# A change to a kernel

A Trainium2 kernel in raw Bass. Each change is traced through the code before it is run; then its result is given, and at the end why.

## The inputs

From the reference program:

~~~python
kernel_name = 'mk_flamingo_gated_d2_seqx_r8_3fe86b'
~~~

The reference program's inputs, by name, type and shape:

~~~text
x: float32 [16, 128, 256]
ctx_2048: float32 [16, 128, 256]
itok_BxS_0_1023: int32 [16, 128]
g_xattn: float32 [2]
g_ffn: float32 [2]
L0_xattn_ssm_kernel: float32 [16, 256]
L0_xattn_D: float32 [16]
L0_ffn_Wr: float32 [16, 256]
L0_ffn_bias: float32 [16]
L0_ffn_Wg: float32 [16, 256, 128]
L0_ffn_Wu: float32 [16, 256, 128]
L0_ffn_Wd: float32 [16, 128, 256]
L0_ffn_sWg: float32 [256, 128]
L0_ffn_sWu: float32 [256, 128]
L0_ffn_sWd: float32 [128, 256]
L1_xattn_W_kvc: float32 [256, 64]
L1_xattn_W_dq: float32 [256, 96]
L1_xattn_W_uq: float32 [96, 2048]
L1_xattn_W_qr: float32 [96, 1024]
L1_xattn_W_uk: float32 [64, 2048]
L1_xattn_W_kr: float32 [64, 64]
L1_xattn_W_uv: float32 [64, 2048]
L1_xattn_W_o: float32 [2048, 256]
L1_ffn_w1: float32 [682, 256]
L1_ffn_w3: float32 [682, 256]
L1_ffn_w2: float32 [256, 682]
~~~

## The kernel

This version passes the check below. Parts that the changes do not touch are left out, as marked.

~~~python
import concourse.bass as bass
from concourse import mybir
from contextlib import ExitStack
B, S, D = 16, 128, 256
NT = 16
DK = D // 128
E, I = 16, 128
NH0, HD0 = 16, 8
NB = 47
H, HD, KVC, QC, R = 16, 128, 64, 96, 64
HID = 682
NC = (HID + 127) // 128
# ... lines 13 to 18 left out
LOOKBACK = 8
SCALE = 1.0 / (HD + R) ** 0.5
C_ID, C_COS, C_SIN, C_K4 = 0, 128, 256, 384
# ... lines 22 to 28 stand in the diff
    ALU = mybir.AluOpType
    ACT = mybir.ActivationFunctionType
    AX = mybir.AxisListType.X
# ... lines 32 to 34 left out
    with ctx:
        def sb(name, shape, dt=f32):
            return ctx.enter_context(nc.sbuf_tensor(name, shape, dt))
        def sem(name):
            return ctx.enter_context(nc.semaphore(name))
        cf = sb("cf", [128, NCF])
        cb = sb("cb", [128, 256], bf16)
        ident, cosT, sinT = cf[:, C_ID:C_ID + 128], cf[:, C_COS:C_COS + 128], cf[:, C_SIN:C_SIN + 128]
# ... lines 43 to 45 left out
        X = sb("X", [128, NT, D])
        XN = sb("XN", [128, NT, D])
        CT = sb("CT", [128, DK, NT, 128])
# ... lines 49 to 53 left out
        sWdn = sb("sWdn", [128, D])
# ... lines 55 to 57 left out
        tg = sb("tg", [128, 4])
        WN = sb("WN", [QC, H // 2, 2, KVC])
        WRA = WE[0:QC, 9216:10240].rearrange("p (m a c) -> p m a c", m=H // 2, a=2)
        WRB = WE[0:QC, 10240:11264].rearrange("p (m a c) -> p m a c", m=H // 2, a=2)
        R2 = sb("R2", [128, 1536])
        CW = sb("CW", [128, H // 2, D])
        Wk2 = sb("Wk2", [128, DK, 2, KVC])
        Wkr2 = sb("Wkr2", [KVC, 2, 2, R])
        Wdqs = sb("Wdqs", [128, DK, QC])
        st = sb("st", [128, NT, 6])
# ... lines 68 to 77 stand in the diff
        wcB = sb("wcB", [128, 2, B])
        eid = sb("eid", [128, NB], i32)
        segi = sb("segi", [128, B], i32)
        segf = sb("segf", [128, B])
        AR = sb("AR", [128, 15872])
        def ar(lo, n):
            return AR[:, lo:lo + n]
# ... lines 85 to 89 left out
        K01 = ar(0, 2048).rearrange("p (b s) -> p b s", b=B)
        K10 = ar(2048, 2048).rearrange("p (b s) -> p b s", b=B)
        KVr = ar(4096, 1024).rearrange("p (b c) -> p b c", b=B)
        maskb = ar(5120, 1024).bitcast(bf16).rearrange("p (b k) -> p b k", b=B)
        RT = ar(6144, 2048)
        SG = 8192
        uqT = ar(SG, H * QC).rearrange("p (h c) -> p h c", h=H)
# ... lines 97 to 111 stand in the diff
        ra = WE[:, 6144:7168].rearrange("p (u n) -> p u n", u=2)
        rbm = WE[:, 7168:8192].rearrange("p (u n) -> p u n", u=2)
# ... lines 114 to 120 stand in the diff
        qc = [XNf[0:QC, 2048 + 512 * i:2560 + 512 * i] for i in range(2)]
        w1f = ar(SG, DK * HID).rearrange("p (k n) -> p k n", k=DK)
        w3f = ar(SG + DK * HID, DK * HID).rearrange("p (k n) -> p k n", k=DK)
# ... lines 124 to 134 left out
        x3n = XNf[:, 3072:4096].rearrange("p (b d) -> p b d", b=4)
# ... lines 136 to 149 stand in the diff
        class Signals:
# ... lines 151 to 163 left out
        s.yg3 = sem("yg3")
# ... lines 165 to 182 stand in the diff
        s.w_ffn = sem("w_ffn")
# ... lines 184 to 195 left out
        s.xn2_T = sem("xn2_T")
# ... lines 197 to 210 stand in the diff
        s.silu = sem("silu")
        s.y_sb = sem("y_sb")
# ... lines 213 to 215 left out
        s.qc_sb = sem("qc_sb")
# ... lines 217 to 222 stand in the diff
        s.exp_done = sem("exp_done")
# ... lines 224 to 240 left out
        s.prod_raw = sem("prod_raw")
# ... lines 242 to 260 stand in the diff
        s.rope_mul = sem("rope_mul")
        s.res3 = sem("res3")
# ... lines 263 to 268 stand in the diff
        s.scale_sb = sem("scale_sb")
        s.xn4 = sem("xn4")
# ... lines 271 to 280 stand in the diff
        s.rstd4 = sem("rstd4")
# ... lines 282 to 287 stand in the diff
        ctx_in = [s.ctx0, s.ctx1, s.ctx2, s.ctx3]
# ... lines 289 to 292 left out
        def _(sp):
            sp.dma_start(cf[:, :], constf).then_inc(s.const, 16)
            for c in range(4):
                for j in range(HD0):
                    src = x.rearrange("b (h j) d -> j b h d", j=HD0)[j]
                    sp.dma_start(X[j * B:(j + 1) * B, 4 * c:4 * c + 4, :], src[:, 4 * c:4 * c + 4, :]).then_inc(x_in[c], 16)
            for dst, src in ((rb[:, :], rbias.unsqueeze(0).to_broadcast([128, E])),
# ... lines 300 to 303 left out
                sp.dma_start(dst, src).then_inc(s.shared_w, 16)
            for k in range(DK):
                for c, w in ((0, Wg), (1, Wu)):
# ... lines 307 to 317 stand in the diff
                for z in range(2):
# ... lines 319 to 324 stand in the diff
            for c in range(4):
                sp.wait_ge(s.sh_res, c + 1)
                for j in range(HD0):
                    dst = Xm.rearrange("b (h j) d -> j b h d", j=HD0)[j]
# ... lines 329 to 341 stand in the diff
                sp.dma_start(WRA[:, :, a, :], src).then_inc(s.qr_w, 16)
                for z in range(2):
                    sp.dma_start(WRB[:, :, a, z * 32:z * 32 + 32], src[:, :, (1 - z) * 32:(1 - z) * 32 + 32]).then_inc(s.qr_w, 16)
            sp.wait_ge(s.res2, B)
            sp.dma_start(w1f, w1T.rearrange("(k p) n -> p k n", p=128)).then_inc(s.w_ffn, 16)
            sp.dma_start(w3f, w3T.rearrange("(k p) n -> p k n", p=128)).then_inc(s.w_ffn, 16)
            sp.wait_ge(s.w_abs, 1)
            sp.dma_start(w2f[:, 0:NC - 1, :], w2T[0:(NC - 1) * 128, :].rearrange("(c p) d -> p c d", p=128)).then_inc(s.w_ffn, 16)
            sp.dma_start(w2f[0:HID - (NC - 1) * 128, NC - 1, :], w2T[(NC - 1) * 128:HID, :]).then_inc(s.w_ffn, 16)
            for b in range(B):
                sp.wait_ge(s.yout, b + 1)
                sp.dma_start(out[b], X[:, b, :]).then_inc(s.out_dma, 16)
            sp.wait_ge(s.out_dma, B * 16)
        @block.scalar
        def _(act):
# ... lines 357 to 371 left out
            nc.scalar.activation(tg[:, :], gt[:, :], ACT.Tanh).then_inc(s.tg_ready, 1)
            for u in range(NT // 2):
                act.wait_ge(s.ctx_xp, u + 1)
                nc.scalar.activation(CT[:, :, 2 * u:2 * u + 2, :],
                                     bank(2 * (u % 2)).rearrange("p (t k n) -> p k t n", t=2, k=DK), ACT.Copy).then_inc(s.ctx_T, 1)
            for u in range(NT // 2):
                act.wait_ge(s.xn2_xp, u + 1)
                nc.scalar.activation(QT[:, :, 2 * u:2 * u + 2, :],
                                     bank(u % 4).rearrange("p (t k n) -> p k t n", t=2, k=DK), ACT.Copy).then_inc(s.xn2_T, 1)
            act.wait_ge(s.max_sub, 1)
            L = RT[:, 0:256]
# ... lines 383 to 411 stand in the diff
                    if n >= 2:
                        act.wait_ge(s.gu_ready, n - 1)
                    nc.scalar.activation(xgT[:, n % 2, :, :], bank(n % 2)[:, 0:256].rearrange("p (k t) -> p k t", k=DK),
                                         ACT.Copy).then_inc(s.xg_T, 1)
                m = n - 1
                if 0 <= m < NB:
# ... lines 418 to 420 left out
                    nc.scalar.activation(sg[:, m % 2, :], bank(2 + m % 2)[:, 0:I], ACT.Silu).then_inc(s.silu, 1)
                m = n - 4
                if m >= 0:
                    act.wait_ge(s.y_sb, m + 1)
                    act.dma_start(YG[m * 128:(m + 1) * 128, :], yb[:, m % 4, :]).then_inc(yg_out[m % 4], 16)
            def latent(g, c):
                if c < 2:
                    act.wait_ge(s.xn3_xp, 2 * g + c + 1)
                    nc.scalar.activation(xbT[:, :, c * 256:(c + 1) * 256], bank(4).rearrange("p (k n) -> p k n", k=DK),
                                         ACT.Copy).then_inc(s.xn3_T, 1)
                else:
                    act.wait_ge(s.qc_ready, g + 1)
                    nc.scalar.activation(qc[g % 2], bank(4)[0:QC, :], ACT.Copy).then_inc(s.qc_sb, 1)
            def q_nope(u):
                act.wait_ge(s.proj_n, u + 1)
                if u >= 2:
# ... lines 437 to 442 stand in the diff
            q_nope(1)
# ... lines 444 to 499 left out
        def _(pe):
            mm = nc.tensor.matmul
            tr = nc.tensor.transpose
# ... lines 503 to 553 left out
            for u in range(NT // 2 + 2):
                if u < NT // 2:
                    pe.wait_ge(s.xn2, 2 * u + 2)
                    if u >= 4:
                        pe.wait_ge(s.xn2_T, u - 3)
# ... lines 559 to 562 left out
                if u >= 2:
                    pe.wait_ge(s.xn2_T, u - 1)
                    for t in range(2 * u - 4, 2 * u - 2):
# ... lines 566 to 583 stand in the diff
                for c in range(2):
# ... lines 585 to 588 left out
                if g == 1:
# ... lines 590 to 644 stand in the diff
                    pe.wait_ge(xg_in[n % 4], 16 * (n // 4 + 1))
# ... lines 646 to 649 left out
                    ins.then_inc(s.xg_xp, 1)
# ... lines 651 to 674 left out
            def latent(g, c):
                if c < 2:
                    pe.wait_ge(s.xn3, 4 * g + 2 * c + 2)
                    if g or c:
                        pe.wait_ge(s.rope_mul, rope_seen(g, c))
                    if c:
                        pe.wait_ge(s.xn3_T, 2 * g + c)
                    elif g:
                        pe.wait_ge(s.qc_ready, g)
                    for b in range(2):
                        for k in range(DK):
                            ins = tr(bank(4)[:, k * 256 + b * 128:k * 256 + (b + 1) * 128], xb[:, 2 * c + b, k * 128:(k + 1) * 128], ident)
                    ins.then_inc(s.xn3_xp, 1)
                else:
                    pe.wait_ge(s.xn3_T, 2 * g + 2)
                    if g:
                        pe.wait_ge(s.rope_mul, rope_seen(g, c))
                    for k in range(DK):
                        ins = mm(bank(4)[0:QC, :], Wdqs[:, k, :], xbT[:, k, :], start=(k == 0), stop=(k == DK - 1))
                    ins.then_inc(s.qc_ready, 1)
# ... lines 695 to 732 left out
            def out_piece(i, b3):
                g, b, half = i // 8, i % 8 // 2, i % 2
                pe.wait_ge(s.ot_ready, 8 * (g + 1))
                for m in range(H // 2):
# ... lines 737 to 747 stand in the diff
                g, m = u // 8, u % 8
# ... lines 749 to 830 left out
            down(3)
# ... lines 832 to 842 stand in the diff
                nc.gpsimd.tensor_scalar(rstd[:, lo:lo + n], mv[:, lo:lo + n, 1], LN_EPS, None, ALU.add).then_inc(s.pool, 1)
                done[0] += 1
                pool.wait_ge(s.pool, done[0])
                tt(rstd[:, lo:lo + n], rstd[:, lo:lo + n], mhalf[:, lo:lo + n], ALU.pow).then_inc(signal, 1)
# ... lines 847 to 861 left out
            for h in range(NT):
# ... lines 863 to 875 stand in the diff
            def gather(b):
                if b >= 4:
                    pool.wait_ge(s.res2, b - 3)
                for q in range(2):
                    pool.indirect_dma_start(out=gb[:, b % 4, q, :], out_offset=None, in_=YG,
                                            in_offset=bass.IndirectOffsetOnAxis(ap=slotB[:, q, b:b + 1], axis=0)).then_inc(gat[b % 4], 16)
            for b in range(4):
                gather(b)
            for b in range(4):
                rsqrt(b, 1, s.ln3_stats, b + 1, s.rstd3)
            for u in range(32):
                pool.wait_ge(s.rope_mul, u + 1)
                if u >= 2:
                    pool.wait_ge(s.s_ready, u - 1)
                tt(Q[64:128, u % 2, 0, :], ra[64:128, u % 2, :], rbm[64:128, u % 2, :], ALU.add).then_inc(s.q_r, 1)
                pool.wait_ge(s.q_r, 2 * u + 1)
                tt(Q[0:64, u % 2, 1, :], ra[0:64, u % 2, :], rbm[0:64, u % 2, :], ALU.add).then_inc(s.q_r, 1)
                pool.wait_ge(s.q_r, 2 * u + 2)
                v = u - 2
# ... lines 895 to 902 stand in the diff
                m = min(128, HID - c * 128)
# ... lines 904 to 908 left out
        def _(dve):
            tt = nc.vector.tensor_tensor
            ts = nc.vector.tensor_scalar
            stt = nc.vector.scalar_tensor_tensor
            red = nc.vector.tensor_reduce
            steps = [0]
            def link(ins):
                steps[0] += 1
                ins.then_inc(s.dve, 1)
                dve.wait_ge(s.dve, steps[0])
# ... lines 919 to 948 left out
            for h in range(NT + 2):
# ... lines 950 to 975 left out
                if 0 <= t < NT:
                    dve.wait_ge(s.rstd2, t + 1)
                    normalise(t, XN[:, t, :]).then_inc(s.xn2, 1)
            dve.wait_ge(s.lg_ready, 1)
            dve.wait_ge(s.shared_w, 5 * 16)
            tt(L, bank(4)[:, 0:256].rearrange("p (t e) -> p t e", t=NT), rb[:, :].unsqueeze(1).to_broadcast([128, NT, E]),
               ALU.add).then_inc(s.lg_sb, 1)
            dve.wait_ge(s.lg_sb, 1)
            def ob(ap):
                return ap.unsqueeze(2).to_broadcast([128, 16, 16])
# ... lines 986 to 991 stand in the diff
            link(red(s16, L, AX, ALU.add))
            link(nc.vector.reciprocal(s16, s16))
            link(tt(L, L, ob(s16), ALU.mult))
            top = R2[:, 0:128].rearrange("p (t v) -> p t v", t=NT)
            idx = R2[:, 128:256].bitcast(u32).rearrange("p (t v) -> p t v", t=NT)
# ... lines 997 to 1002 stand in the diff
            idf = R2[:, 256:288].rearrange("p (v t) -> p v t", v=2)
            link(nc.vector.tensor_copy(idf.rearrange("p v t -> p t v"), idx[:, :, 0:2]))
            oh = RT[:, 256:768].rearrange("p (v t e) -> p v t e", v=2, t=NT)
            for v in range(2):
                ins = tt(oh[:, v], ob(idf[:, v, :]), mb(cf[:, C_IOTA:C_IOTA + 16]), ALU.is_equal)
# ... lines 1008 to 1013 stand in the diff
            link(ts(m16, m16, tg[:, 2:3], None, ALU.mult))
# ... lines 1015 to 1017 left out
            dve.wait_ge(s.counts, 1)
# ... lines 1019 to 1031 left out
            tt(Rb[:, 0:NT, :], rank, Rb[:, 0:NT, :], ALU.add).then_inc(s.cnt_read, 1)
            dve.wait_ge(s.cnt_read, 1)
            slf = R2[:, 288:320].rearrange("p (v t) -> p v t", v=2)
            for v in range(2):
# ... lines 1036 to 1041 stand in the diff
                         cf[:, C_J:C_J + HD0].unsqueeze(1).to_broadcast([128, NT, HD0]), ALU.mult)
            ins.then_inc(s.spread, 1)
            dve.wait_ge(s.spread, 1)
            tb = R2[:, 0:NB * E].rearrange("p (n e) -> p n e", e=E)
            ef = R2[:, 768:768 + NB]
            link(tt(tb, en_.unsqueeze(1).to_broadcast([128, NB, E]), cf[:, C_BLK:C_BLK + NB].unsqueeze(2).to_broadcast([128, NB, E]), ALU.is_le))
            link(red(ef, tb, AX, ALU.add))
# ... lines 1049 to 1070 stand in the diff
            for c in range(2):
                d = R2[:, 0:1024].rearrange("p (b k) -> p b k", b=8)
                link(tt(d, cf[:, C_K4:C_K4 + 128].unsqueeze(1).to_broadcast([128, 8, 128]),
                        segf[:, 8 * c:8 * c + 8].unsqueeze(2).to_broadcast([128, 8, 128]), ALU.subtract))
# ... lines 1075 to 1092 stand in the diff
                    if n >= 2:
                        dve.wait_ge(s.h_xp, n - 1)
                    tt(hh[:, n % 2, :], sg[:, n % 2, :], bank(2 + n % 2)[:, I:2 * I], ALU.mult).then_inc(s.h_ready, 1)
                m = n - 1
                if 0 <= m < NB:
# ... lines 1098 to 1100 left out
                    nc.vector.tensor_copy(hT[:, m % 2, :], bank(4 + m % 2)[:, 0:I]).then_inc(s.h_T, 1)
# ... lines 1102 to 1134 left out
            def scales():
                dve.wait_ge(s.scale_r, 1)
                ts(sc, bank(4)[:, 0:3], 1.0 / (HID * D), None, ALU.mult).then_inc(s.scale_sb, 1)
# ... lines 1138 to 1141 left out
            def ternary(i):
                w, q, n = ((w1f, w1q, DK * HID), (w3f, w3q, DK * HID), (w2f, w2q, NC * D))[i]
                w, q = w.rearrange("p k n -> p (k n)"), q.rearrange("p k n -> p (k n)")
                low = wtmp[:, 0:n]
# ... lines 1146 to 1151 stand in the diff
                row(b)
            rope(0)
            rope(1)
            for u in range(33):
                if 0 <= u - 1 < 24 and (u - 1) % 8 < 4:
                    row(4 * ((u - 1) // 8 + 1) + (u - 1) % 8)
                if u < 32:
# ... lines 1159 to 1162 left out
                    ts(nm[:, u % 2, :], mx[:, u % 2, :], -SCALE, None, ALU.mult).then_inc(s.max_ready, 1)
# ... lines 1164 to 1235 left out
def _constants():
    import numpy as np
    p = np.arange(128)
    cf = np.zeros((128, NCF), np.float32)
# ... lines 1240 to 1248 left out
    cf[:, C_IOTA:C_IOTA + 16] = np.arange(16)
    cf[:, C_BLK:C_BLK + NB] = np.arange(NB)
# ... lines 1251 to 1256 stand in the diff
           L1_xattn_W_uq, L1_xattn_W_qr, L1_xattn_W_uk, L1_xattn_W_kr, L1_xattn_W_uv, L1_xattn_W_o,
# ... lines 1258 to 1268 left out
    cf = _constants()
# ... lines 1270 to 1287 left out
~~~

## The check

Each version is built for the chip and then run in the instruction-level simulator with its race detector on. The run must end, and the outputs must be finite and agree with the reference within bounds. A version can fail by a data race, a semaphore race, a deadlock, NaN or inf, wrong values, a read of memory that it has not written, or a refusal by the build. The simulator fills memory that was never written with NaN and refuses most reads of bytes that still belong to an earlier tile.

## Change 1, to the kernel above

~~~diff
--- before.py
+++ after.py
@@ -22,7 +22,8 @@
 C_TRI, C_THR, C_IOTA, C_BLK, C_UP = 512, 768, 784, 800, 800 + NB
 C_J = C_UP + 128
 C_B = C_J + HD0
-NCF = C_B + B
+C_P = C_B + B
+NCF = C_P + 1
 def flamingo_kernel(nc, x, ctxd, segT, gates, ssm, ssmD, WrT, rbias, Wg, Wu, Wd, sWg, sWu, sWd,
                     Wkvc, Wdq, WuqT, Wqr, WukT, Wkr, WuvT, Wo, w1T, w3T, w2T, constf, out):
     f32, bf16, i32, u32 = mybir.dt.float32, mybir.dt.bfloat16, mybir.dt.int32, mybir.dt.uint32
@@ -68,10 +69,11 @@
         mv = sb("mv", [128, NT, 2])
         rstd = sb("rstd", [128, NT])
         mhalf = sb("mhalf", [128, NT])
-        zero = sb("zero", [128, D])
+        tok = sb("tok", [128, NB], i32)
         zk = sb("zk", [NH0, 384])
         dsb = sb("dsb", [NH0, 1])
         small = sb("small", [128, 64])
+        small2 = sb("small2", [128, 128])
         wc = sb("wc", [128, 2, NT])
         slot = sb("slot", [128, 2, NT], i32)
         slotB = sb("slotB", [128, 2, B], i32)
@@ -97,15 +99,22 @@
         ukT = ar(SG + 1536, H * KVC).rearrange("p (h c) -> p h c", h=H)
         uvT = ar(SG + 2560, H * KVC).rearrange("p (h c) -> p h c", h=H)
         wo = ar(SG + 3584, H * D).rearrange("p (h d) -> p h d", h=H)
-        xg = ar(SG, 4 * D).rearrange("p (u d) -> p u d", u=4)
-        xgT = ar(SG + 1024, 2 * D).rearrange("p (u k t) -> p u k t", u=2, k=DK)
-        sg = ar(SG + 1536, 2 * I).rearrange("p (u d) -> p u d", u=2)
-        hh = ar(SG + 1792, 2 * I).rearrange("p (u d) -> p u d", u=2)
-        hT = ar(SG + 2048, 2 * I).rearrange("p (u d) -> p u d", u=2)
-        yb = ar(SG + 2304, 4 * D).rearrange("p (u d) -> p u d", u=4)
-        gb = ar(SG + 3328, 8 * D).rearrange("p (u s d) -> p u s d", u=4, s=2)
+        XNf = XN[:, :, :].rearrange("p t d -> p (t d)")
+        xg = XNf[:, 0:1024].rearrange("p (u d) -> p u d", u=4)
+        xgT = XNf[:, 1024:1536].rearrange("p (u k t) -> p u k t", u=2, k=DK)
+        sg = XNf[:, 1536:1792].rearrange("p (u d) -> p u d", u=2)
+        hh = XNf[:, 1792:2048].rearrange("p (u d) -> p u d", u=2)
+        hT = XNf[:, 2048:2304].rearrange("p (u d) -> p u d", u=2)
+        yb = XNf[:, 2304:3328].rearrange("p (u d) -> p u d", u=4)
+        gb = RT.rearrange("p (u s d) -> p u s d", u=4, s=2)
+        place = ar(0, 2048).bitcast(bf16).rearrange("p (v t n) -> p v t n", v=2, t=NT)
+        shs = ar(2048, 2048).rearrange("p (u n) -> p u n", u=4)
+        blkT = ar(4096, 16 * NB).bitcast(bf16).rearrange("p (v t n) -> p v t n", v=2, t=NT)
+        blkP = ar(4096 + 16 * NB, 16 * NB).bitcast(bf16).rearrange("p (v t n) -> p v t n", v=2, t=NT)
+        blk1 = RT[:, 1024:1024 + 16 * NB].bitcast(bf16).rearrange("p (v t n) -> p v t n", v=2, t=NT)
+        posf = small2[:, 0:32].rearrange("p (v t) -> p v t", v=2)
+        blkf = small2[:, 32:64].rearrange("p (v t) -> p v t", v=2)
         SP4 = R2[:, 1024:1536].rearrange("p (v n) -> p v n", v=4)
-        shs = RT[:, 1024:2048].rearrange("p (u n) -> p u n", u=2)
         Q = WE[:, 0:2048].rearrange("p (u h n) -> p u h n", u=2, h=2)
         P = WE[:, 2048:4096].rearrange("p (u i k) -> p u i k", u=2, i=8)
         PT = WE[:, 4096:6144].rearrange("p (u i k) -> p u i k", u=2, i=8)
@@ -114,7 +123,6 @@
         O = WE[:, 8192:9216].rearrange("p (u b h c) -> p u b h c", u=2, b=4, h=2)
         CTf = CT[:, :, :, :].rearrange("p k t n -> p (k t n)")
         QTf = QT[:, :, :, :].rearrange("p k t n -> p (k t n)")
-        XNf = XN[:, :, :].rearrange("p t d -> p (t d)")
         OT = [v.rearrange("p (m b q) -> p m b q", m=H // 2, b=4) for v in (CTf, QTf)]
         xb = XNf[:, 0:1024].rearrange("p (b d) -> p b d", b=4)
         xbT = XNf[:, 1024:2048].rearrange("p (k n) -> p k n", k=DK)
@@ -136,14 +144,14 @@
         xp = [[XNf[:, 1024 * i + 512 * j:1024 * i + 512 * (j + 1)].bitcast(f16).rearrange("p (k n) -> p k n", k=DK)
                for j in range(2)] for i in range(2)]
         wtmp = XNf[:, 0:1536]
-        rs = RT[:, 0:16].rearrange("p (u i) -> p u i", u=2)
-        nm = RT[:, 16:32].rearrange("p (u i) -> p u i", u=2)
-        mx = RT[:, 32:48].rearrange("p (u i) -> p u i", u=2)
-        ri = RT[:, 48:64].rearrange("p (u i) -> p u i", u=2)
+        rs = R2[:, 0:16].rearrange("p (u i) -> p u i", u=2)
+        nm = R2[:, 16:32].rearrange("p (u i) -> p u i", u=2)
+        mx = R2[:, 32:48].rearrange("p (u i) -> p u i", u=2)
+        ri = R2[:, 48:64].rearrange("p (u i) -> p u i", u=2)
         PSt = ctx.enter_context(nc.psum_tensor("PS", [128, 8, 512], f32))
         def bank(k, n=1):
             return PSt[:, k, :] if n == 1 else PSt[:, k:k + n, :]
-        XG = nc.dram_tensor("XG", [NB * 128, D], f32, kind="Internal").ap()
+        Xn = nc.dram_tensor("Xn", [NT * 128, D], f32, kind="Internal").ap()
         YG = nc.dram_tensor("YG", [NB * 128, D], f32, kind="Internal").ap()
         Z = nc.dram_tensor("Z", [NH0, 384], f32, kind="Internal").ap()
         Xm = nc.dram_tensor("Xm", [B, S, D], f32, kind="Internal").ap()
@@ -165,18 +173,14 @@
         s.const = sem("const")
         s.shared_w = sem("shared_w")
         s.moe_w = sem("moe_w")
-        s.memsets = sem("memsets")
-        s.zinit = sem("zinit")
         s.ab_w = sem("ab_w")
         s.seg = sem("seg")
+        s.xn2 = sem("xn2")
+        s.xn_out = sem("xn_out")
         s.out_ready = sem("out_ready")
         s.sh_res = sem("sh_res")
         s.xm_out = sem("xm_out")
         s.xin = sem("xin")
-        s.scat = sem("scat")
-        s.cw_ready = sem("cw_ready")
-        s.ab_ready = sem("ab_ready")
-        s.xg_xp = sem("xg_xp")
         s.y_blk = sem("y_blk")
         s.qr_w = sem("qr_w")
         s.res2 = sem("res2")
@@ -197,14 +201,8 @@
         s.max_sub = sem("max_sub")
         s.exp_r = sem("exp_r")
         s.sh_up = sem("sh_up")
-        s.sh_h = sem("sh_h")
         s.sh_silu = sem("sh_silu")
-        s.ab_sb = sem("ab_sb")
-        s.cw_sb = sem("cw_sb")
-        s.kc_ready = sem("kc_ready")
-        s.kc_sb = sem("kc_sb")
-        s.kt_ready = sem("kt_ready")
-        s.kt_sb = sem("kt_sb")
+        s.xg_xp = sem("xg_xp")
         s.gu_ready = sem("gu_ready")
         s.xg_T = sem("xg_T")
         s.h_ready = sem("h_ready")
@@ -217,6 +215,14 @@
         s.proj_n = sem("proj_n")
         s.s_ready = sem("s_ready")
         s.q_n = sem("q_n")
+        s.kc_ready = sem("kc_ready")
+        s.kc_sb = sem("kc_sb")
+        s.ab_ready = sem("ab_ready")
+        s.ab_sb = sem("ab_sb")
+        s.cw_ready = sem("cw_ready")
+        s.cw_sb = sem("cw_sb")
+        s.kt_ready = sem("kt_ready")
+        s.kt_sb = sem("kt_sb")
         s.max_ready = sem("max_ready")
         s.p_xp = sem("p_xp")
         s.o_ready = sem("o_ready")
@@ -242,19 +248,19 @@
         s.y_ready = sem("y_ready")
         s.prod_ready = sem("prod_ready")
         s.ln2_stats = sem("ln2_stats")
-        s.xn2 = sem("xn2")
         s.lg_ready = sem("lg_ready")
+        s.sh_h = sem("sh_h")
+        s.onehot = sem("onehot")
+        s.counts = sem("counts")
+        s.places = sem("places")
+        s.tok_ps = sem("tok_ps")
         s.lg_sb = sem("lg_sb")
         s.sh_dn = sem("sh_dn")
-        s.onehot = sem("onehot")
-        s.counts = sem("counts")
+        s.spread = sem("spread")
         s.cnt_read = sem("cnt_read")
-        s.spread = sem("spread")
         s.spread_ps = sem("spread_ps")
+        s.slots = sem("slots")
         s.slotsB = sem("slotsB")
-        s.kr_mul = sem("kr_mul")
-        s.kr_ready = sem("kr_ready")
-        s.slots = sem("slots")
         s.h_T = sem("h_T")
         s.h_xp = sem("h_xp")
         s.xn3 = sem("xn3")
@@ -263,6 +269,8 @@
         s.proj = sem("proj")
         s.q_r = sem("q_r")
         s.pt_d = sem("pt_d")
+        s.kr_mul = sem("kr_mul")
+        s.kr_ready = sem("kr_ready")
         s.mask = sem("mask")
         s.kr_sb = sem("kr_sb")
         s.scale_r = sem("scale_r")
@@ -271,10 +279,12 @@
         s.split_lo = sem("split_lo")
         s.g_lo = sem("g_lo")
         s.ternary = sem("ternary")
+        s.memsets = sem("memsets")
         s.pool = sem("pool")
         s.ln1_stats = sem("ln1_stats")
         s.rstd1 = sem("rstd1")
         s.rstd2 = sem("rstd2")
+        s.tokens = sem("tokens")
         s.ln3_stats = sem("ln3_stats")
         s.rstd3 = sem("rstd3")
         s.d_stats = sem("d_stats")
@@ -282,6 +292,7 @@
         s.g_r = sem("g_r")
         s.g_mid = sem("g_mid")
         s.dve = sem("dve")
+        s.pos = sem("pos")
         xg_in = [sem(f"xg_in{i}") for i in range(4)]
         toep = [sem(f"toep{i}") for i in range(4)]
         gat = [sem(f"gat{i}") for i in range(4)]
@@ -307,11 +318,6 @@
                     sp.dma_start(WGU[:, k, :, c * I:(c + 1) * I],
                                  w.rearrange("e (k p) c -> k p e c", p=128)[k]).then_inc(s.moe_w, 16)
             sp.dma_start(WD, Wd.rearrange("e p d -> p e d")).then_inc(s.moe_w, 16)
-            sp.wait_ge(s.memsets, 1)
-            XGz = XG.rearrange("(n p) d -> p n d", p=128)
-            for c in range(0, NB, 12):
-                n = min(12, NB - c)
-                sp.dma_start(XGz[:, c:c + n, :], zero[:, :].unsqueeze(1).to_broadcast([128, n, D])).then_inc(s.zinit, 16)
             for a in range(2):
                 sp.dma_start(Wk2[:, :, a, :], Wkvc.rearrange("(k p) c -> p k c", p=128)).then_inc(s.ab_w, 16)
                 sp.dma_start(Wkr2[:, 0, a, :], Wkr).then_inc(s.ab_w, 16)
@@ -319,6 +325,9 @@
                     sp.dma_start(Wkr2[:, 1, a, z * 32:z * 32 + 32], Wkr[:, (1 - z) * 32:(1 - z) * 32 + 32]).then_inc(s.ab_w, 16)
             sp.dma_start(Wdqs[:, :, :], Wdq.rearrange("(k p) c -> p k c", p=128)).then_inc(s.ab_w, 16)
             sp.dma_start(segi[:, :], segT).then_inc(s.seg, 16)
+            for t in range(NT):
+                sp.wait_ge(s.xn2, t + 1)
+                sp.dma_start(Xn[t * 128:(t + 1) * 128, :], XN[:, t, :]).then_inc(s.xn_out, 16)
             sp.wait_ge(s.out_ready, NT)
             for dst, src in ((uqT, WuqT), (ukT, WukT), (uvT, WuvT), (wo, Wo)):
                 sp.dma_start(dst, src.rearrange("(h p) c -> p h c", p=128)).then_inc(s.ab_w, 16)
@@ -329,13 +338,6 @@
                     sp.dma_start(dst[:, 4 * c:4 * c + 4, :], X[j * B:(j + 1) * B, 4 * c:4 * c + 4, :]).then_inc(s.xm_out, 16)
             sp.wait_ge(s.xm_out, 4 * HD0 * 16)
             sp.dma_start(X[:, :, :], Xm.rearrange("b s d -> s b d")).then_inc(s.xin, 16)
-            sp.wait_ge(s.scat, 2 * NT * 16)
-            sp.wait_ge(s.cw_ready, 4)
-            sp.wait_ge(s.ab_ready, 2)
-            for n in range(NB):
-                if n >= 4:
-                    sp.wait_ge(s.xg_xp, n - 3)
-                sp.dma_start(xg[:, n % 4, :], XG[n * 128:(n + 1) * 128, :]).then_inc(xg_in[n % 4], 16)
             sp.wait_ge(s.y_blk, NB)
             for a in range(2):
                 src = Wqr.rearrange("q (m a c) -> q m a c", a=2, c=R)[:, :, 1 - a, :]
@@ -383,29 +385,7 @@
             nc.scalar.activation(L, L, ACT.Exp).then_inc(s.exp_r, 1)
             for g in range(4):
                 act.wait_ge(s.sh_up, g + 1)
-                if g >= 2:
-                    act.wait_ge(s.sh_h, g - 1)
-                nc.scalar.activation(shs[:, g % 2, :], bank(2 * (g % 2)), ACT.Silu).then_inc(s.sh_silu, 1)
-            for c in range(2):
-                act.wait_ge(s.ab_ready, c + 1)
-                nc.scalar.activation(WN[:, 4 * c:4 * c + 4, :, :], bank(4 + c)[0:QC, :].rearrange("p (m a c) -> p m a c", a=2, c=KVC),
-                                     ACT.Copy).then_inc(s.ab_sb, 1)
-            for c in range(4):
-                act.wait_ge(s.cw_ready, c + 1)
-                nc.scalar.activation(CW[:, 2 * c:2 * c + 2, :], bank(6 + c % 2).rearrange("p (m d) -> p m d", m=2),
-                                     ACT.Copy).then_inc(s.cw_sb, 1)
-            for c in range(4):
-                act.wait_ge(s.kc_ready, c + 1)
-                for lo, dst in ((0, K01), (64, K10)):
-                    for j4 in range(4):
-                        h = 4 * c + j4
-                        ins = nc.scalar.activation(
-                            dst[lo:lo + 64, :, h * HD0:(h + 1) * HD0].rearrange("p b j -> p j b"),
-                            bank(c % 2)[lo:lo + 64, j4 * 128:(j4 + 1) * 128].rearrange("p (j b) -> p j b", j=HD0), ACT.Copy)
-                ins.then_inc(s.kc_sb, 1)
-            for c in range(2):
-                act.wait_ge(s.kt_ready, c + 1)
-                nc.scalar.activation(KVr[:, 8 * c:8 * c + 8, :], bank(6 + c).rearrange("p (b c) -> p b c", b=8), ACT.Copy).then_inc(s.kt_sb, 1)
+                nc.scalar.activation(shs[:, g, :], bank(2 * (g % 2)), ACT.Silu).then_inc(s.sh_silu, 1)
             for n in range(NB + 4):
                 if n < NB:
                     act.wait_ge(s.xg_xp, n + 1)
@@ -437,6 +417,26 @@
                     act.wait_ge(s.s_ready, u - 1)
                 nc.scalar.activation(Q[0:64, u % 2, 0, :], bank(2)[0:64, :], ACT.Copy)
                 nc.scalar.activation(Q[64:128, u % 2, 1, :], bank(2)[64:128, :], ACT.Copy).then_inc(s.q_n, 1)
+            for c in range(4):
+                act.wait_ge(s.kc_ready, c + 1)
+                for lo, dst in ((0, K01), (64, K10)):
+                    for j4 in range(4):
+                        h = 4 * c + j4
+                        ins = nc.scalar.activation(
+                            dst[lo:lo + 64, :, h * HD0:(h + 1) * HD0].rearrange("p b j -> p j b"),
+                            bank(c % 2)[lo:lo + 64, j4 * 128:(j4 + 1) * 128].rearrange("p (j b) -> p j b", j=HD0), ACT.Copy)
+                ins.then_inc(s.kc_sb, 1)
+            for c in range(2):
+                act.wait_ge(s.ab_ready, c + 1)
+                nc.scalar.activation(WN[:, 4 * c:4 * c + 4, :, :], bank(4 + c)[0:QC, :].rearrange("p (m a c) -> p m a c", a=2, c=KVC),
+                                     ACT.Copy).then_inc(s.ab_sb, 1)
+            for c in range(4):
+                act.wait_ge(s.cw_ready, c + 1)
+                nc.scalar.activation(CW[:, 2 * c:2 * c + 2, :], bank(6 + c % 2).rearrange("p (m d) -> p m d", m=2),
+                                     ACT.Copy).then_inc(s.cw_sb, 1)
+            for c in range(2):
+                act.wait_ge(s.kt_ready, c + 1)
+                nc.scalar.activation(KVr[:, 8 * c:8 * c + 8, :], bank(6 + c).rearrange("p (b c) -> p b c", b=8), ACT.Copy).then_inc(s.kt_sb, 1)
             for c in range(3):
                 latent(0, c)
             q_nope(0)
@@ -566,18 +566,7 @@
                         for k in range(DK):
                             ins = mm(bank(4)[:, t * E:(t + 1) * E], QT[:, k, t, :], Wr[:, k, :], start=(k == 0), stop=(k == DK - 1))
             ins.then_inc(s.lg_ready, 1)
-            def sh_down(g):
-                pe.wait_ge(s.sh_h, g + 1)
-                if g >= 1:
-                    pe.wait_ge(s.sh_res, g)
-                if g == 0:
-                    pe.wait_ge(s.lg_sb, 1)
-                for t in range(4):
-                    ins = mm(bank(4 + t // 2)[:, (t % 2) * 256:(t % 2 + 1) * 256], shs[:, g % 2, t * 128:(t + 1) * 128], sWdn[:, :],
-                             start=True, stop=True)
-                ins.then_inc(s.sh_dn, 1)
             Mb = RT[:, 768:896].bitcast(bf16)
-            pe.wait_ge(s.xn2_T, NT // 2)
             for g in range(4):
                 if g >= 2:
                     pe.wait_ge(s.sh_h, g - 1)
@@ -590,55 +579,32 @@
                     pe.wait_ge(s.onehot, 1)
                     mm(bank(6)[:, 0:256], trib, Mb, start=True, stop=True)
                     mm(bank(6)[:, 256:512], onesb[:, :], Mb, start=True, stop=True).then_inc(s.counts, 1)
-                if g >= 1:
-                    sh_down(g - 1)
-            sh_down(3)
-            pe.wait_ge(s.ab_w, 13 * 16)
-            pe.wait_ge(s.sh_res, 4)
-            for c in range(2):
-                for i in range(8):
-                    h = 8 * c + i
-                    ins = mm(bank(4 + c)[0:QC, i * KVC:(i + 1) * KVC], uqT[:, h, :], ukT[:, h, :], start=True, stop=True)
-                ins.then_inc(s.ab_ready, 1)
+            pe.wait_ge(s.places, 1)
+            for z, w in enumerate((blkT, blkP)):
+                for v in range(2):
+                    for t in range(NT):
+                        ins = mm(bank(7)[:, z * NB:(z + 1) * NB], place[:, v, t, :], w[:, v, t, :],
+                                 start=(v == 0 and t == 0), stop=(v == 1 and t == NT - 1))
+            ins.then_inc(s.tok_ps, 1)
+            pe.wait_ge(s.lg_sb, 1)
+            for g in range(4):
+                pe.wait_ge(s.sh_h, (1, 3, 4, 4)[g])
+                if g == 3:
+                    pe.wait_ge(s.sh_res, 1)
+                for t in range(4):
+                    b4 = (4, 0, 2, 4)[g] + t // 2
+                    ins = mm(bank(b4)[:, (t % 2) * 256:(t % 2 + 1) * 256], shs[:, g, t * 128:(t + 1) * 128], sWdn[:, :],
+                             start=True, stop=True)
+                ins.then_inc(s.sh_dn, 1)
+            pe.wait_ge(s.spread, 1)
             pe.wait_ge(s.cnt_read, 1)
-            pe.wait_ge(s.spread, 1)
             for v in range(4):
-                ins = mm(bank(7)[:, v * B:(v + 1) * B], SP4[:, v, :], cf[:, C_B:C_B + B], start=True, stop=True)
+                ins = mm(bank(6)[:, v * B:(v + 1) * B], SP4[:, v, :], cf[:, C_B:C_B + B], start=True, stop=True)
             ins.then_inc(s.spread_ps, 1)
-            pe.wait_ge(s.slotsB, 1)
-            for c in range(4):
-                if c >= 2:
-                    pe.wait_ge(s.cw_sb, c - 1)
-                for i in range(4):
-                    h = 4 * c + i
-                    lo = 64 * (h % 2)
-                    ins = mm(bank(6 + c % 2)[lo:lo + 64, (i // 2) * 256:(i // 2 + 1) * 256], uvT[:, h, :], wo[:, h, :],
-                             start=True, stop=True)
-                ins.then_inc(s.cw_ready, 1)
-            for c in range(4):
-                if c >= 2:
-                    pe.wait_ge(s.kc_sb, c - 1)
-                for k in range(DK):
-                    ins = mm(bank(c % 2), Wk2[:, k, :, :].rearrange("p a c -> p (a c)"),
-                             CT[:, k, 4 * c:4 * c + 4, :].rearrange("p t n -> p (t n)"), start=(k == 0), stop=(k == DK - 1))
-                ins.then_inc(s.kc_ready, 1)
-            pe.wait_ge(s.kc_sb, 4)
-            for c in range(4):
-                if c >= 1:
-                    pe.wait_ge(s.kr_mul, c)
-                for z in range(2):
-                    ins = mm(bank(2 + z), Wkr2[:, z, :, :].rearrange("p a c -> p (a c)"),
-                             K01[0:64, 4 * c:4 * c + 4, :].rearrange("p b s -> p (b s)"), start=True, stop=True)
-                ins.then_inc(s.kr_ready, 1)
-            pe.wait_ge(s.cw_sb, 4)
-            for c in range(2):
-                for i in range(8):
-                    ins = tr(bank(6 + c)[:, i * 64:(i + 1) * 64], K01[0:64, 8 * c + i, :], ident[0:64, 0:64])
-                ins.then_inc(s.kt_ready, 1)
             pe.wait_ge(s.slots, 1)
             pe.wait_ge(s.moe_w, 5 * 16)
-            pe.wait_ge(s.kt_sb, 2)
-            pe.wait_ge(s.kr_mul, 4)
+            pe.wait_ge(s.slotsB, 1)
+            pe.wait_ge(s.sh_res, 4)
             experts = {}
             for n in range(NB + 3):
                 if n < NB:
@@ -737,11 +703,49 @@
                     ins = mm(bank(b3)[:, 0:128], OT[g % 2][:, m, b, :], CW[:, m, half * 128:(half + 1) * 128],
                              start=(m == 0), stop=(m == H // 2 - 1))
                 ins.then_inc(s.op_ready, 1)
+            pe.wait_ge(s.y_sb, NB)
+            pe.wait_ge(s.ab_w, 13 * 16)
+            for c in range(4):
+                if c >= 2:
+                    pe.wait_ge(s.kc_sb, c - 1)
+                for k in range(DK):
+                    ins = mm(bank(c % 2), Wk2[:, k, :, :].rearrange("p a c -> p (a c)"),
+                             CT[:, k, 4 * c:4 * c + 4, :].rearrange("p t n -> p (t n)"), start=(k == 0), stop=(k == DK - 1))
+                ins.then_inc(s.kc_ready, 1)
+            for c in range(2):
+                for i in range(8):
+                    h = 8 * c + i
+                    ins = mm(bank(4 + c)[0:QC, i * KVC:(i + 1) * KVC], uqT[:, h, :], ukT[:, h, :], start=True, stop=True)
+                ins.then_inc(s.ab_ready, 1)
+            for c in range(4):
+                if c >= 2:
+                    pe.wait_ge(s.cw_sb, c - 1)
+                for i in range(4):
+                    h = 4 * c + i
+                    lo = 64 * (h % 2)
+                    ins = mm(bank(6 + c % 2)[lo:lo + 64, (i // 2) * 256:(i // 2 + 1) * 256], uvT[:, h, :], wo[:, h, :],
+                             start=True, stop=True)
+                ins.then_inc(s.cw_ready, 1)
+            pe.wait_ge(s.kc_sb, 4)
+            for c in range(4):
+                if c >= 2:
+                    pe.wait_ge(s.kr_mul, c - 1)
+                for z in range(2):
+                    ins = mm(bank(2 * (c % 2) + z), Wkr2[:, z, :, :].rearrange("p a c -> p (a c)"),
+                             K01[0:64, 4 * c:4 * c + 4, :].rearrange("p b s -> p (b s)"), start=True, stop=True)
+                ins.then_inc(s.kr_ready, 1)
+            pe.wait_ge(s.cw_sb, 4)
+            for c in range(2):
+                for i in range(8):
+                    ins = tr(bank(6 + c)[:, i * 64:(i + 1) * 64], K01[0:64, 8 * c + i, :], ident[0:64, 0:64])
+                ins.then_inc(s.kt_ready, 1)
+            pe.wait_ge(s.ab_sb, 2)
+            for c in range(3):
+                latent(0, c)
             pe.wait_ge(s.mask, 2)
             pe.wait_ge(s.kr_sb, 4)
+            pe.wait_ge(s.kt_sb, 2)
             pe.wait_ge(s.qr_w, 6 * 16)
-            for c in range(3):
-                latent(0, c)
             project(0, 0, (s.qc_sb, 1))
             project(1, 0, None)
             for u in range(33):
@@ -832,11 +836,10 @@
         @block.gpsimd
         def _(pool):
             tt = nc.gpsimd.tensor_tensor
-            nc.gpsimd.memset(zero[:, :], 0.0).then_inc(s.memsets, 1)
             nc.gpsimd.memset(mhalf[:, :], -0.5)
             nc.gpsimd.memset(onesb[:, :], 1.0)
             nc.gpsimd.memset(onesf[:, :], 1.0).then_inc(s.memsets, 1)
-            pool.wait_ge(s.memsets, 2)
+            pool.wait_ge(s.memsets, 1)
             done = [0]
             def rsqrt(lo, n, wait, value, signal):
                 pool.wait_ge(wait, value)
@@ -863,13 +866,13 @@
                 if h + 2 < NT:
                     products(h + 2)
                 rsqrt(h, 1, s.ln2_stats, h + 1, s.rstd2)
-            pool.wait_ge(s.zinit, 4 * 16)
-            pool.wait_ge(s.slots, 1)
-            pool.wait_ge(s.xn2, NT)
-            for t in range(NT):
-                for q in range(2):
-                    pool.indirect_dma_start(out=XG, out_offset=bass.IndirectOffsetOnAxis(ap=slot[:, q, t:t + 1], axis=0),
-                                            in_=XN[:, t, :], in_offset=None).then_inc(s.scat, 16)
+            pool.wait_ge(s.xn_out, NT * 16)
+            pool.wait_ge(s.tokens, 1)
+            for n in range(NB):
+                if n >= 4:
+                    pool.wait_ge(s.xg_xp, n - 3)
+                pool.indirect_dma_start(out=xg[:, n % 4, :], out_offset=None, in_=Xn,
+                                        in_offset=bass.IndirectOffsetOnAxis(ap=tok[:, n:n + 1], axis=0)).then_inc(xg_in[n % 4], 16)
             for i in range(4):
                 pool.wait_ge(yg_out[i], 16 * ((NB - i + 3) // 4))
             pool.wait_ge(s.slotsB, 1)
@@ -895,8 +898,8 @@
                 if 0 <= v < 24 and v % 8 < 4:
                     b = 4 * (v // 8 + 1) + v % 8
                     rsqrt(b, 1, s.ln3_stats, b + 1, s.rstd3)
-                if 0 <= v + 1 < 24 and (v + 1) % 8 < 4:
-                    gather(4 * ((v + 1) // 8 + 1) + (v + 1) % 8)
+                if 0 <= v + 2 < 24 and (v + 2) % 8 < 4:
+                    gather(4 * ((v + 2) // 8 + 1) + (v + 2) % 8)
             rsqrt(0, 4, s.d_stats, 1, s.rstd4)
             for n in range(4 * NC):
                 g, c = n // NC, n % NC
@@ -986,6 +989,9 @@
             def mb(ap):
                 return ap.unsqueeze(1).to_broadcast([128, 16, 16])
             m16, s16 = small[:, 0:16], small[:, 16:32]
+            def shared_h(g):
+                dve.wait_ge(s.sh_silu, g + 1)
+                tt(shs[:, g, :], shs[:, g, :], bank(2 * (g % 2) + 1), ALU.mult).then_inc(s.sh_h, 1)
             link(red(m16, L, AX, ALU.max))
             tt(L, L, ob(m16), ALU.subtract).then_inc(s.max_sub, 1)
             dve.wait_ge(s.exp_r, 1)
@@ -997,6 +1003,7 @@
             for t in range(NT):
                 ins = nc.vector.max(top[:, t, :], L[:, t, :])
             link(ins)
+            shared_h(0)
             for t in range(NT):
                 ins = nc.vector.max_index(idx[:, t, :], top[:, t, :], L[:, t, :])
             link(ins)
@@ -1008,6 +1015,7 @@
             link(ins)
             Mb = RT[:, 768:896].bitcast(bf16).rearrange("p (t e) -> p t e", t=NT)
             tt(Mb, oh[:, 0], oh[:, 1], ALU.add).then_inc(s.onehot, 1)
+            shared_h(1)
             link(tt(m16, top[:, :, 0], top[:, :, 1], ALU.add))
             link(ts(m16, m16, W_EPS, None, ALU.add))
             link(nc.vector.reciprocal(m16, m16))
@@ -1036,6 +1044,25 @@
                 link(tt(tmp, oh[:, v], Rb[:, 0:NT, :], ALU.mult))
                 link(red(slf[:, v, :], tmp, AX, ALU.add))
             link(nc.vector.tensor_copy(slot[:, :, :], slf))
+            bits = small2[:, 64:128].bitcast(i32).rearrange("p (a v t) -> p a v t", a=2, v=2)
+            ts(bits[:, 0], slot[:, :, :], 127, None, ALU.bitwise_and)
+            link(ts(bits[:, 1], slot[:, :, :], 7, None, ALU.logical_shift_right))
+            ts(posf, bits[:, 0], float(LOOKBACK // 2), None, ALU.add)
+            nc.vector.tensor_copy(blkf, bits[:, 1]).then_inc(s.pos, 1)
+            dve.wait_ge(s.pos, 1)
+            blk_c = cf[:, C_BLK:C_BLK + NB].unsqueeze(1).to_broadcast([128, 32, NB])
+            flat = "p v t n -> p (v t) n"
+            link(tt(blk1.rearrange(flat), blk_c, blkf.rearrange("p v t -> p (v t)").unsqueeze(2).to_broadcast([128, 32, NB]), ALU.is_equal))
+            tt(place.rearrange(flat), cf[:, C_K4:C_K4 + 128].unsqueeze(1).to_broadcast([128, 32, 128]),
+               posf.rearrange("p v t -> p (v t)").unsqueeze(2).to_broadcast([128, 32, 128]), ALU.is_equal)
+            for v in range(2):
+                tt(blkT[:, v], blk1[:, v], cf[:, C_IOTA:C_IOTA + NT].unsqueeze(2).to_broadcast([128, NT, NB]), ALU.mult)
+            ts(blkP, blk1, cf[:, C_P:C_P + 1], None, ALU.mult).then_inc(s.places, 1)
+            shared_h(2)
+            part = R2[:, 896:896 + NB]
+            dve.wait_ge(s.tok_ps, 1)
+            link(nc.vector.tensor_copy(part, bank(7)[:, NB:2 * NB]))
+            stt(tok[:, :], bank(7)[:, 0:NB], 128.0, part, ALU.mult, ALU.add).then_inc(s.tokens, 1)
             for v in range(4):
                 src = slf[:, v, :] if v < 2 else wc[:, v - 2, :]
                 ins = tt(SP4[:, v, :].rearrange("p (h j) -> p h j", j=HD0), src.unsqueeze(2).to_broadcast([128, NT, HD0]),
@@ -1049,22 +1076,18 @@
             link(ts(ef, ef, float(E - 1), None, ALU.min))
             nc.vector.tensor_copy(eid[:, :], ef).then_inc(s.slots, 1)
             dve.wait_ge(s.slots, 1)
-            for g in range(5):
-                if g < 4:
-                    dve.wait_ge(s.sh_silu, g + 1)
-                    if g >= 2:
-                        dve.wait_ge(s.sh_dn, g - 1)
-                    tt(shs[:, g % 2, :], shs[:, g % 2, :], bank(2 * (g % 2) + 1), ALU.mult).then_inc(s.sh_h, 1)
-                if g >= 1:
-                    dve.wait_ge(s.sh_dn, g)
-                    for c in range(2):
-                        t = 4 * (g - 1) + 2 * c
-                        ins = stt(X[:, t:t + 2, :], bank(4 + c).rearrange("p (t d) -> p t d", t=2), tg[:, 2:3], X[:, t:t + 2, :], ALU.mult, ALU.add)
-                    ins.then_inc(s.sh_res, 1)
-            dve.wait_ge(s.sh_res, 4)
+            shared_h(3)
+            dve.wait_ge(s.sh_h, 4)
+            for g in range(4):
+                dve.wait_ge(s.sh_dn, g + 1)
+                for c in range(2):
+                    t = 4 * g + 2 * c
+                    ins = stt(X[:, t:t + 2, :], bank((4, 0, 2, 4)[g] + c).rearrange("p (t d) -> p t d", t=2), tg[:, 2:3],
+                              X[:, t:t + 2, :], ALU.mult, ALU.add)
+                ins.then_inc(s.sh_res, 1)
             dve.wait_ge(s.spread_ps, 1)
-            nc.vector.tensor_copy(slotB[:, :, :], bank(7)[:, 0:2 * B].rearrange("p (v b) -> p v b", v=2))
-            nc.vector.tensor_copy(wcB[:, :, :], bank(7)[:, 2 * B:4 * B].rearrange("p (v b) -> p v b", v=2)).then_inc(s.slotsB, 1)
+            nc.vector.tensor_copy(slotB[:, :, :], bank(6)[:, 0:2 * B].rearrange("p (v b) -> p v b", v=2))
+            nc.vector.tensor_copy(wcB[:, :, :], bank(6)[:, 2 * B:4 * B].rearrange("p (v b) -> p v b", v=2)).then_inc(s.slotsB, 1)
             dve.wait_ge(s.slotsB, 1)
             dve.wait_ge(s.seg, 16)
             link(nc.vector.tensor_copy(segf[:, :], segi[:, :]))
@@ -1075,18 +1098,6 @@
                 link(tt(d, d, d, ALU.mult))
                 ts(maskb[:, 8 * c:8 * c + 8, :], d, (LOOKBACK / 2.0) ** 2, NEG, ALU.is_gt, ALU.mult).then_inc(s.mask, 1)
                 dve.wait_ge(s.mask, c + 1)
-            for c in range(4):
-                dve.wait_ge(s.kr_ready, c + 1)
-                for z, w in enumerate((cosT, sinT)):
-                    ins = tt(R2[:, z * 512:(z + 1) * 512].rearrange("p (b s) -> p b s", b=4),
-                             bank(2 + z).rearrange("p (b s) -> p b s", b=4), w.unsqueeze(1).to_broadcast([128, 4, 128]), ALU.mult)
-                ins.then_inc(s.kr_mul, 1)
-                dve.wait_ge(s.kr_mul, c + 1)
-                for lo, dst in ((64, K01), (0, K10)):
-                    ins = tt(dst[lo:lo + 64, 4 * c:4 * c + 4, :].rearrange("p b s -> p (b s)"), R2[lo:lo + 64, 0:512],
-                             R2[lo:lo + 64, 512:1024], ALU.add)
-                ins.then_inc(s.kr_sb, 1)
-                dve.wait_ge(s.kr_sb, c + 1)
             for n in range(NB + 2):
                 if n < NB:
                     dve.wait_ge(s.silu, n + 1)
@@ -1146,6 +1157,18 @@
                 link(ts(low, w, small[:, 46 + i:47 + i], None, ALU.is_lt))
                 stt(q, w, small[:, 43 + i:44 + i], low, ALU.is_gt, ALU.subtract).then_inc(s.ternary, 1)
                 dve.wait_ge(s.ternary, i + 1)
+            for c in range(4):
+                dve.wait_ge(s.kr_ready, c + 1)
+                for z, w in enumerate((cosT, sinT)):
+                    ins = tt(R2[:, z * 512:(z + 1) * 512].rearrange("p (b s) -> p b s", b=4),
+                             bank(2 * (c % 2) + z).rearrange("p (b s) -> p b s", b=4), w.unsqueeze(1).to_broadcast([128, 4, 128]), ALU.mult)
+                ins.then_inc(s.kr_mul, 1)
+                dve.wait_ge(s.kr_mul, c + 1)
+                for lo, dst in ((64, K01), (0, K10)):
+                    ins = tt(dst[lo:lo + 64, 4 * c:4 * c + 4, :].rearrange("p b s -> p (b s)"), R2[lo:lo + 64, 0:512],
+                             R2[lo:lo + 64, 512:1024], ALU.add)
+                ins.then_inc(s.kr_sb, 1)
+                dve.wait_ge(s.kr_sb, c + 1)
             for b in range(4):
                 combine(b)
             for b in range(4):
@@ -1251,6 +1274,7 @@
     cf[:, C_UP:C_UP + 128] = np.triu(np.ones((128, 128)), 1)
     cf[:, C_J:C_J + HD0] = p[:, None] // B == np.arange(HD0)
     cf[:, C_B:C_B + B] = p[:, None] % B == np.arange(B)
+    cf[:, C_P] = p
     return cf
 def kernel(x, ctx_2048, itok_BxS_0_1023, g_xattn, g_ffn, L0_xattn_ssm_kernel, L0_xattn_D, L0_ffn_Wr, L0_ffn_bias,
            L0_ffn_Wg, L0_ffn_Wu, L0_ffn_Wd, L0_ffn_sWg, L0_ffn_sWu, L0_ffn_sWd, L1_xattn_W_kvc, L1_xattn_W_dq,
~~~

### Trace

1. Hunks in order.
- Constants: `NCF = C_P + 1`, with a new iota column `C_P`.
- SBUF: `zero` removed; `tok` and `small2` added.
- Views: the MoE buffers move from `SG` to `XNf`, `gb` to all of `RT`, `shs` to four slots at AR 2048..4095. New `place`, `blkT`, `blkP`, `blk1`, `posf`, `blkf`. `rs/nm/mx/ri` move to `R2[:, 0:64]`.
- DRAM: `Xn` replaces `XG`. Semaphores: `xn_out`, `places`, `tok_ps`, `tokens`, `pos` added; `zinit`, `scat` removed.
- SP: writes `Xn`; no zero fill, no `xg` loads.
- ACT and PE: the kc/ab/cw/kt work moves behind the experts; shared-down uses banks 4,0,2,4; spread uses bank 6; tokens use bank 7.
- Pool: memset count, gather by token, gathers one trip earlier.
- DVE: `shared_h`, token tables, residuals, rope of K moved.

2. Sizes. `place` needs 2·16·128 = 4096 bf16 = 2048 words: AR 0..2047. `blkT` is 1504 bf16 = 752 words: 4096..4847; `blkP` 4848..5599; `blk1` is RT 1024..1775. `bits` is 2·2·16 = 64 words, `small2` 64..127. SBUF: 1024 bytes leave, 188 + 512 + 4 arrive, so the total shrinks.

3. Are the tokens right? The mask distance `K4 - seg` against `LOOKBACK / 2` fits K4 = k + 4, though the fill is left out; `posf` adds 4 to `slot & 127`, so equality picks the position. `blk1` compares `slot >> 7` with 0..46. `blkT` holds t (0..15) and `blkP` holds p (0..127), both exact in bf16. The sum over 32 matmuls has one term per filled slot, and `stt` forms 128·t + p, at most 2047. An empty slot gives 0, a valid row of `Xn`; its result is never gathered from `YG`. `stt` takes one PSUM input, `part` being SBUF. The AND and shift operate on int32 slots, integer in raw-bit mode. Values hold.

4. Two groups in bank 7: z=0 finishes, then z=1 starts with `start` in other columns. The Trainium skill's PSUM page says the first matmul's flag clears bits, not data, over the bank. The finished group survives.

5. `shared_h` chain by hand. sh_up(0), (1) use banks 0-1, 2-3; `shared_h(0)` raises `sh_h` to 1, letting sh_up(2) reuse banks 0-1. `shared_h(1)` is issued after `onehot` is raised; what DVE needs before `onehot`, `sh_silu` 1 included, follows from PE work ahead of the g==1 wait, so that wait does not hang. DVE then waits `counts`, which PE issues in trip 1, before its trip-2 and trip-3 waits on `sh_h` 1 and 2. PE then waits `places`, raised before `shared_h(2)`. DVE waits `tok_ps`, which needs only `places`. No cycle.

6. Shared-down banks. g=0: banks 4-5 after `lg_sb`, the read of the logits. g=1: banks 0-1 after `sh_h` 3, which follows the silu and product of g=2 there. g=2: banks 2-3 after `sh_h` 4. g=3: banks 4-5 again after `sh_res` 1. DVE reaches the residual loop after `shared_h(3)`; each trip waits `sh_dn` g+1. PE needs `sh_res` 1 only at g=3. Spread writes bank 6 after `cnt_read`, so the counts are read. Order closed by `(1, 3, 4, 4)[g]`.

7. Removed `pe.wait_ge(s.xn2_T, NT // 2)`: the logits loop runs u to 9 and waits `xn2_T` 8, the same value.

8. `xg` in `XNf[:, 0:1024]` overwrites XN tiles 0-3. Could a pending read remain? The `Xn` stores are counted: pool waits `xn_out` at 256, all 16 DMAs. PE's transposes of XN precede `tok_ps`, hence `tokens`. Both bind the first gather. Trip n=4 waits `xg_xp` 1; n=46 waits 43. PE waits 16·(n//4+1) on slot n%4, and the next DMA of the slot starts only after that one was consumed. The Xn DRAM read follows the full count.

9. Later tenants: `x3n` at 3072 meets `yb` 2304..3327, and `qc` meets `yb` too. Pool waits each `yg_out` total before `gather`, and combine waits on the gathers. `gb` covers RT: L, oh, Mb and blk1 are dead once `slotsB` is raised, since DVE passed `spread_ps` and PE passed `counts`. `maskb` at 5120 overlaps `blkP`; PE's reads end at `tok_ps`, which DVE waited for.

10. Expert loop entry: PE waits `slots`, `slotsB`, `sh_res` 4. Banks 0-5 are evacuated, bank 6 copied by `slotsB`, bank 7 by `tokens`, ahead of `slots` on DVE.

11. Moved block. PE waits `y_sb` NB, then kc in banks 0-1, ab in 4-5, cw in 6-7; all expert readers precede the last `y_sb`. ACT runs kc, ab, cw, kt; PE's cw(2) wait on `cw_sb` 1 needs ACT past kc and ab, whose signals PE already gave. kr alternates bank pairs 0-1 and 2-3; trip 2 waits `kr_mul` 1, trip 3 `kr_mul` 2. `ab_w` counts 2+2+4+1+4 = 13. Latent reuses bank 4 after `ab_sb` 2. `project` follows `kr_sb` 4, so bank 2 is free. K01/K10 overwrite `place` and `shs` only after `kc_ready`, behind PE's reads.

12. DVE now does experts, then kr, then combine. PE's latent waits `xn3`, from `row`, after combine; combine needs pool's gathers and ACT's stores, already done. `kr_sb` waits on PE come after latent, with DVE past kr by then. No cycle.

13. Earlier gathers: at u=0 `gather(4)` waits `res2` 1, from the first combines; at u=8 `gather(8)` waits `res2` 5. The inside of `row` is left out, but row(4) comes at DVE u=1, long before. u=19 gives b=15, the last.

14. `s.memsets` now reaches 1. Pool's printed wait is 1; other waits on it, if any, are left out. Remaining uses of R2 in combine and row, if any, are also left out; the printed R2 uses on DVE end at `kr_sb` before `mx` is written.

15. No printed line yields a fault. The riskiest new access is the token gather into XN bytes, closed by `pool.wait_ge(s.xn_out, NT * 16)` and `pool.wait_ge(s.tokens, 1)`. The remaining doubt lies in the unseen tenants of RT and R2. The forecast is a pass.

Verdict before the run: it passes the check (chance of passing: 77 in 100).

### Result

The version failed with a data race.

~~~text
RaceCondition: Serialization hazard (Pool instruction with Q7 core 4 reading SBUF partitions 64-79 then Pool instruction with Q7 core 0 reading SBUF partitions 64-79): the earlier instruction completes at semaphore $243 >= 64 and engine Pool has only waited for $243 >= 32 when the current instruction issues; two Q7 cores both reading, or both writing, the same 16 SBUF partitions at the same time can corrupt data and hang the Pool engine (seen on trn2 hardware). Make the Pool engine wait for the earlier instruction's completion before it issues the current one.
Earlier instruction:
I-7069 :  PL DMACopy out=[dt.float32@AR_set+6400:[[15872, 128], [1, 256]]] in=[dt.float32@YG_set:[[256, 6016], [1, 256]], dt.int32@slotB_set+20:[[32, 128], [1, 1]], R[Pool_last_index_7067]] queue=qPoolDynamic mode=Copy oob_is_err=True cce_op=AluOpType.bypass single_packet=False ant_dge_precooked=False  update:S[gat0]+=16
Current instruction:
I-7071 :  PL TensorTensor wait:S[rope_mul]>=2 out=[dt.float32@WE_set+787456:[[12288, 64], [1, 512]]] in=[dt.float32@WE_set+793088:[[12288, 64], [1, 512]], dt.float32@WE_set+794112:[[12288, 64], [1, 512]]] op=AluOpType.add  update:S[q_r]++1
~~~

## Trying a fix

The earlier instruction is the second DMA of `gather(4)`: its output offset 6400 is 6144 + 256, and index offset 20 is 16 + 4. Q7 core 4 reads indices in partitions 64-79. The current instruction is the `Q[64:128]` add of trip 1, whose core 0 takes the same partitions. `gat[0]` counts 32 per gathered `b`, so `gather(4)` ends at 64; Pool is ordered only after 32. The change to `v + 2` issues it in trip 0, and `rope_mul` 2 comes from `rope(1)`, ahead of the DVE loop; formerly `rope_mul` 3 stood between, likely behind `combine(4)`. Pool needs the exact count of the previous trip's gather before its half-partition add. A wait there keeps the early issue and covers all twelve looped gathers. Token gathers meet only full-partition Pool work first.

~~~diff
--- before.py
+++ after.py
@@ -891,4 +891,7 @@
                 if u >= 2:
                     pool.wait_ge(s.s_ready, u - 1)
+                if 0 <= u - 1 < 24 and (u - 1) % 8 < 4:
+                    b = 4 * ((u - 1) // 8 + 1) + (u - 1) % 8
+                    pool.wait_ge(gat[b % 4], 32 * (b // 4 + 1))
                 tt(Q[64:128, u % 2, 0, :], ra[64:128, u % 2, :], rbm[64:128, u % 2, :], ALU.add).then_inc(s.q_r, 1)
                 pool.wait_ge(s.q_r, 2 * u + 1)
~~~

Trip 1 now waits for `gat[0]` 64, trip 2 for `gat[1]` 64, and trips 9 and 17 for 96 and 128, each before the shifted cores start. The DMAs were issued one trip earlier and need no later engine step, so the wait closes no cycle. The next use of each semaphore follows in Pool order. What remains is a second fault behind the first, most likely in left-out users of `R2` or `RT`; a pass is more likely. Chance of passing: 82 in 100.

The patched version passed the check.

The run confirms that this race is gone and that the left-out users of `R2` and `RT` raised no second fault; the patched version was not run on a chip. The patch cures the fault and keeps the early issue. It gives up the overlap of each looped gather with the next trip's adds. That the former order came from `combine(4)` stays a guess at left-out lines.

## Why change 1 failed

The deciding rule comes from the message: two Q7 cores must not both read the same 16 partitions at once, and disjoint destinations do not help. Before the change `gather(4)` ended trip u = 1, so the add after it waited for a later `rope_mul` count, which left-out DVE lines likely put behind the gather's use. The hazard is real on trn2: by the message it can corrupt data and hang the Pool engine.

The trace in hindsight. Step 13 went wrong. It asked only whether the earlier gather could start: "at u=0 `gather(4)` waits `res2` 1". It never asked what Pool issues next while the gather is in flight, or whether the two need an order although their destinations, `RT` and `WE`, are disjoint.

The printed code showed the gap. The gather takes its indices from `slotB[:, q, b:b + 1]`, all 128 partitions, while the next add starts at partition 64. `rope(1)` is printed before `for u in range(33):`, and `row(4)` belongs to DVE's u = 1. The Trainium skill's GPSIMD page warns that consecutive Pool instructions are not a barrier between cores, though its case is a read of what another core wrote; the message extends it to read against read.

Step 13's arithmetic, last gather b = 15 at u = 19, is right. Step 15's "No printed line yields a fault" falls with it.

To carry over. When a Pool gather is moved earlier, look at the Pool instructions that can now issue while it is in flight: where an operand starts at another partition, so that a different Q7 core reads the same 16 partitions that the gather reads, find the wait or explicit Pool drain that already proves the gather's full semaphore count.
